# A change to a kernel

A Trainium2 kernel in Tile for eight cores. Each change is traced through the code before it is run; then its result is given, and at the end why.

## The inputs

From the reference program:

~~~python
kernel_name = 'mk_hybrid_d1_jaxref_r4_0144c8'
~~~

The reference program's inputs, by name, type and shape, before any split over the cores:

~~~text
L0_attn_a_x: bfloat16 [8, 1024, 256]
L0_attn_a_W_qkv: bfloat16 [768, 256]
L0_attn_a_b_qkv: bfloat16 [768]
L0_attn_a_W_o: bfloat16 [256, 256]
L0_attn_a_b_o: bfloat16 [256]
L0_attn_b_W_qkv: bfloat16 [256, 768]
L0_attn_b_W_out: bfloat16 [256, 256]
L0_attn_b_b_out: bfloat16 [256]
L0_ffn_w_gate: bfloat16 [704, 256]
L0_ffn_w_up: bfloat16 [704, 256]
L0_ffn_w_down: bfloat16 [256, 704]
~~~

## The kernel

This version passes the check below.

~~~python
import heapq
import numpy as np
import ml_dtypes
import concourse.bass as bass
from concourse import mybir
from contextlib import ExitStack
A = mybir.AluOpType
F = mybir.ActivationFunctionType
D = mybir.dt
AX = mybir.AxisListType
BF = ml_dtypes.bfloat16
NT = 8
FLOOR = 1e-12 * 16384.0
def input_shard_spec():
    return {"L0_attn_a_x": (("core_a", "core_b", "hbm"), None, None)}
def _tables():
    p = np.arange(128)
    parts = {}
    parts["ident"] = np.eye(128)
    g = p % 64 == 0
    ok_prev = (p[:, None] > p[None, :]) | g[:, None] | g[None, :]
    parts["prev"] = np.where(ok_prev, 0.0, -30000.0)
    inv = 1.0 / 10000.0 ** (np.arange(8, dtype=np.float32) / np.float32(8))
    ang = np.arange(1024, dtype=np.float32)[None, :] * inv[(p % 16) // 2][:, None].astype(np.float32)
    parts["cos"] = np.cos(ang.astype(np.float64))
    parts["sin"] = np.sin(ang.astype(np.float64))
    hh = p // 16
    parts["hm"] = np.repeat((hh[:, None] == np.arange(8)[None, :]).astype(float)[:, :, None], 2, axis=2).reshape(128, 16)
    m = np.arange(32)
    parts["selq"] = ((p[None, :] == 64 * (m % 2)[:, None])).astype(float)
    gm = (m // 2)[:, None] == np.arange(16)[None, :]
    parts["gm"] = np.repeat(gm.astype(float)[:, :, None], 17, axis=2).reshape(32, 272)
    parts = {k: np.concatenate([a, np.zeros((128 - a.shape[0], a.shape[1]))]) for k, a in parts.items()}
    off, o = {}, 0
    for k, v in parts.items():
        off[k] = (o, v.shape[1])
        o += v.shape[1]
    tab = np.concatenate(list(parts.values()), axis=1).astype(BF)
    f = np.zeros((128, 8), np.float32)
    f[:, 2] = np.where(g, -30000.0, 0.0)
    f[:, 3] = -0.5
    f[:, 4] = 0.5
    return tab, off, f
def kernel(tc, ins, outs):
    nc = tc.nc
    v, g, s, t = nc.vector, nc.gpsimd, nc.scalar, nc.tensor
    bf, f32, f16, u16 = D.bfloat16, D.float32, D.float16, D.uint16
    tabnp, off, fnp = _tables()
    tabd = nc.inline_tensor(tabnp)
    fd = nc.inline_tensor(fnp)
    groups = [list(range(8))]
    with ExitStack() as es:
        cst = es.enter_context(tc.sbuf_pool(name="cst", bufs=1))
        wk = es.enter_context(tc.sbuf_pool(name="wk", bufs=2))
        pp = es.enter_context(tc.sbuf_pool(name="pp", bufs=5))
        psS = es.enter_context(tc.psum_pool(name="psS", bufs=2))
        psT = es.enter_context(tc.psum_pool(name="psT", bufs=1))
        psO = es.enter_context(tc.psum_pool(name="psO", bufs=1))
        psF = es.enter_context(tc.psum_pool(name="psF", bufs=2))
        psA = es.enter_context(tc.psum_pool(name="psA", bufs=1))
        pid = nc.sync.partition_id()
        tab = cst.tile([128, tabnp.shape[1]], bf, name="tab")
        ftab = cst.tile([128, 8], f32, name="ftab")
        X = cst.tile([128, NT, 256], bf, name="X")
        xv = ins["L0_attn_a_x"][0].rearrange("(i p) d -> p i d", p=128)
        setup = cst.tile([128, 4480], bf, name="setup")
        gqf = setup[:]
        wqkv_a = gqf[:, 0:1536].rearrange("p (a b) -> p a b", b=256)
        wo_a = gqf[:, 1536:2048].rearrange("p (a b) -> p a b", b=256)
        wgu_s = gqf[0:88, 2048:2560].rearrange("p (a b) -> p a b", b=256)
        wdn_s = gqf[0:32, 2560:3264]
        wq = gqf[0:88, 3264:3776].rearrange("p (a b) -> p a b", b=256)
        wd = gqf[0:32, 3776:4480]
        brow = cst.tile([1, 768], bf, name="brow")
        bvc = cst.tile([128, 2], bf, name="bvc")
        boa = cst.tile([1, 256], bf, name="boa")
        bob = cst.tile([1, 256], bf, name="bob")
        wqkv_b = cst.tile([128, 2, 768], bf, name="wqkv_b")
        wout_b = cst.tile([128, 2, 256], bf, name="wout_b")
        def T(name):
            o, n = off[name]
            return tab[:, o:o + n]
        ident = T("ident")
        nc.sync.dma_start(out=X[:, 0:2], in_=xv[:, 0:2])
        nc.scalar.dma_start(out=tab[:, 0:128], in_=tabd[:, 0:128])
        nc.sync.dma_start(out=wqkv_a[:], in_=ins["L0_attn_a_W_qkv"][:].rearrange("(c p) k -> p c k", p=128))
        nc.scalar.dma_start(out=ftab[:], in_=fd[:, :])
        for k, nm in enumerate(("gate", "up")):
            src = ins["L0_ffn_w_" + nm][:].rearrange("(b j) k -> j b k", j=16)
            for jj in range(2):
                nc.sync.dma_start(out=wgu_s[44 * jj:44 * jj + 44, k, :], in_=src[bass.ds(pid * 2 + jj, 1), :, :])
        src = ins["L0_ffn_w_down"][:].rearrange("(b j) k -> j b k", j=16)
        for jj in range(2):
            nc.sync.dma_start(out=wdn_s[16 * jj:16 * jj + 16, :], in_=src[bass.ds(pid * 2 + jj, 1), :, :])
        nc.scalar.dma_start(out=wo_a[:], in_=ins["L0_attn_a_W_o"][:].rearrange("(c p) k -> p c k", p=128))
        bq = ins["L0_attn_a_b_qkv"]
        nc.scalar.dma_start(out=brow[:], in_=bq[:].unsqueeze(0))
        nc.scalar.dma_start(out=bvc[:], in_=bq[512:768].rearrange("(c p) -> p c", p=128))
        nc.scalar.dma_start(out=boa[:], in_=ins["L0_attn_a_b_o"][:].unsqueeze(0))
        nc.sync.dma_start(out=X[:, 2:8], in_=xv[:, 2:8])
        nc.scalar.dma_start(out=tab[:, 128:], in_=tabd[:, 128:])
        wb = ins["L0_attn_b_W_qkv"][:].rearrange("(b j) n -> j b n", j=16)
        for c in range(2):
            for j in range(8):
                eng = nc.scalar if j % 2 else nc.sync
                eng.dma_start(out=wqkv_b[16 * j:16 * j + 16, c, :], in_=wb[8 * c + j])
        nc.scalar.dma_start(out=wout_b[:], in_=ins["L0_attn_b_W_out"][:].rearrange("(c p) k -> p c k", p=128))
        nc.scalar.dma_start(out=bob[:], in_=ins["L0_attn_b_b_out"][:].unsqueeze(0))
        every = cst.tile([128, NT, 8, 256], bf, name="every")
        WA = cst.tile([128, 8, 544], bf, name="WA")
        ones = cst.tile([1, 128], bf, name="ones")
        v.memset(ones[:], 1.0)
        wqkvT = cst.tile([128, 2, 768], bf, name="wqkvT")
        woT = cst.tile([128, 2, 256], bf, name="woT")
        a_done = [False]
        cnt = [0]
        def pmA(shape, dt):
            return psS.tile(shape, dt, name="mS", tag="S")
        def pmB(shape, dt):
            return psA.tile(shape, dt, name="mA", tag="mA")
        def pmF(shape, dt):
            cnt[0] += 1
            if a_done[0] and cnt[0] % 2:
                return psS.tile(shape, dt, name="mFS", tag="S")
            return psF.tile(shape, dt, name="mF", tag="mF")
        def tr_weights(src, nch, dst):
            for c in range(2):
                for b in range(0, nch, 6):
                    n = min(6, nch - b)
                    ps = pmF([128, 1024], bf)
                    for q in range(n):
                        t.transpose(ps[:, 128 * q:128 * q + 128], src[:, b + q, 128 * c:128 * c + 128], ident)
                    nc.any.tensor_copy(dst[:, c, 128 * b:128 * (b + n)], ps[:, :128 * n])
        Va = cst.tile([128, NT, 16, 17], bf, name="Va")
        Vb = cst.tile([128, NT, 16, 17], bf, name="Vb")
        Ka = cst.tile([128, NT, 2, 128], bf, name="Ka")
        QmA = [cst.tile([128, 2, 8, 128], bf, name="QmA%d" % k) for k in range(2)]
        QmB = [cst.tile([128, 2, 8, 128], bf, name="QmB%d" % k) for k in range(2)]
        QKG = cst.tile([128, 4, NT, 16], bf, name="QKG")
        QKB = cst.tile([128, NT, 4, 128], bf, name="QKB")
        VG = cst.tile([128, 2, 8, 17], bf, name="VG")
        wsw = cst.tile([128, 2, 512], bf, name="wsw")
        def quant(dst, src, nb, P, k6, key, vj, rstd=None):
            am = wk.tile([128, nb], f32, name="am" + key)
            s2 = wk.tile([128, nb], f32, name="s2" + key)
            rs = wk.tile([128, nb], bf, name="rs" + key)
            sb = wk.tile([128, nb], bf, name="sb" + key)
            v16 = wk.tile([128, nb * 16], f16, name="v16" + key)
            v.tensor_reduce(am[:P], src, axis=AX.X, op=A.max, apply_absolute_value=True)
            if rstd is None:
                v.tensor_scalar(s2[:P], am[:P], 16384.0 / 6.0, 1e-12 * 16384.0 / k6, op0=A.mult, op1=A.max)
                g.tensor_scalar(sb[:P], am[:P], k6 * 16384.0 / 6.0, 1e-12 * 16384.0, op0=A.mult, op1=A.max)
            else:
                v.tensor_scalar(s2[:P], am[:P], 16384.0 / 6.0, rstd[1], op0=A.mult, op1=A.max)
                v.tensor_scalar(sb[:P], s2[:P], rstd[0], FLOOR, op0=A.mult, op1=A.mult)
            with nc.allow_low_precision(reason="bf16 block scales"):
                v.reciprocal(rs[:P], s2[:P])
            if vj:
                vv = v16[:P].rearrange("p (j b) -> p j b", b=nb)
                sj, dj = src.rearrange("p b j -> p j b"), dst.rearrange("p b j -> p j b")
                rb, sbb = rs[:P].unsqueeze(1).to_broadcast([P, 16, nb]), sb[:P].unsqueeze(1).to_broadcast([P, 16, nb])
            else:
                vv = v16[:P].rearrange("p (b j) -> p b j", j=16)
                sj, dj = src, dst
                rb, sbb = rs[:P].unsqueeze(2).to_broadcast([P, nb, 16]), sb[:P].unsqueeze(2).to_broadcast([P, nb, 16])
            yield 0.9
            v.tensor_tensor(vv, sj, rb, op=A.mult)
            vb = v16[:P].bitcast(u16)
            v.tensor_scalar(vb, vb, 255.0, None, op0=A.add)
            yield 0.8
            v.tensor_scalar(vb, vb, 0xFE00, None, op0=A.bitwise_and)
            v.tensor_tensor(dj, vv, sbb, op=A.mult)
            yield 0.8
        def run(gen):
            for _ in gen:
                pass
        share = cst.tile([128, 544], bf, name="share")
        def prep_ffn():
            for k in range(2):
                run(quant(wq[:, k].rearrange("p (j b) -> p b j", b=16),
                          wgu_s[:, k].rearrange("p (b j) -> p b j", j=16), 16, 88, 1.0, "x2", False))
            ps = pmF([128, 1024], bf)
            for k in range(2):
                for kc in range(2):
                    q = 2 * k + kc
                    t.transpose(ps[:, 88 * q:88 * q + 88], wq[:, k, 128 * kc:128 * kc + 128], ident[:88, :88])
            nc.any.tensor_copy(share[:, 0:352], ps[:, 0:352])
            run(quant(wd[:].rearrange("p (j b) -> p b j", b=44), wdn_s[:].rearrange("p (b j) -> p b j", j=16), 44, 32, 1.0, "h2", False))
            ps = pmF([128, 1024], bf)
            for kc in range(6):
                P = 128 if kc < 5 else 64
                t.transpose(ps[:P, 32 * kc:32 * kc + 32], wd[:, 128 * kc:128 * kc + P], ident[:32, :32])
            nc.any.tensor_copy(share[:, 352:512], ps[:, 0:160])
            nc.any.tensor_copy(share[0:64, 512:544], ps[0:64, 160:192])
            g.memset(share[64:128, 512:544], 0.0)
        def wgu_rhs(k, c, hf):
            o = 176 * k + 88 * c
            return WA[:, 4 * hf:4 * hf + 4, o:o + 88]
        def wdn_rhs(kc, P, natural):
            w = WA[:P, :, 352 + 32 * kc:352 + 32 * kc + 32]
            if natural:
                return w.rearrange("p r (two b) -> p b r two", b=16)
            return w
        def perm(ap):
            return ap.rearrange("p (b j) -> p j b", j=16)
        def ln_stats(x, key):
            st = wk.tile([128, 6], f32, name="st" + key)
            mv = wk.tile([128, 2], f32, name="mv" + key)
            rr = wk.tile([128, 2], f32, name="rr" + key)
            v.bn_stats(st[:], x)
            v.bn_aggr(mv[:], st[:])
            n = 2 if key[0] == "f" else 1
            v.tensor_scalar(mv[:, 1:2], mv[:, 1:2], 1e-5, None, op0=A.add)
            g.tensor_tensor(rr[:, 0:n], mv[:, 1:2].to_broadcast([128, n]), ftab[:, 3:3 + n], op=A.pow)
            return mv, rr
        def transpose2(src, key, pm):
            ps = pm([128, 1024], bf)
            for c in range(2):
                t.transpose(ps[:, 128 * c:128 * c + 128], src[:, 128 * c:128 * c + 128], ident)
            xT = wk.tile([128, 2, 128], bf, name="xT" + key)
            nc.any.tensor_copy(xT[:].rearrange("p a b -> p (a b)"), ps[:, 0:256])
            return xT
        def attn_block(i, j, Qm, Kt, Vt, O, mask, first, last, lane):
            pend = pends[lane]
            def mm1(r):
                S = s_bank(lane)
                c, hh = r // 2, 4 * (r % 2)
                if mask == "prev":
                    t.matmul(S[:], ident, T(mask).unsqueeze(1).to_broadcast([128, 4, 128]), start=True, stop=False)
                t.matmul(S[:], Kt(j, c), Qm[:, c, hh:hh + 4, :], start=(mask != "prev"), stop=True)
                P = pp.tile([128, 4, 128], bf, name="P" + lane, tag="P" + lane)
                s.activation(P[:].rearrange("p a b -> p (a b)"), S[:].rearrange("p a b -> p (a b)"), F.Exp, scale=0.25)
                if mask == "diag":
                    g.affine_select(out=P[:], in_=P[:], pattern=[[0, 4], [1, 128]], base=0, channel_multiplier=-1,
                                    compare_op=A.is_ge, fill=0.0)
                return P
            def mm2(r, P):
                for q in range(4):
                    h = 4 * r + q
                    t.matmul(O[:, h, :], P[:, q, :], Vt[:, j, h, :], start=(first and r == 0 and q == 0),
                             stop=last, skip_group_check=True)
            for r in range(4):
                P = mm1(r)
                yield 0.5
                pend.append((mm2, r, P))
                while len(pend) > 3:
                    f, rr_, PP = pend.pop(0)
                    f(rr_, PP)
        pends = {"A": [], "B": []}
        def s_bank(lane):
            if lane == "A":
                return psS.tile([128, 4, 128], f32, name="S", tag="S")
            return psT.tile([128, 4, 128], f32, name="SB", tag="SB")
        def flush(lane):
            pend = pends[lane]
            while pend:
                f, rr_, PP = pend.pop(0)
                f(rr_, PP)
        def diag_q(Qm, Q):
            for h in range(8):
                nc.sync.dma_start(out=Qm[16 * h:16 * h + 16, :, h, :], in_=Q[16 * h:16 * h + 16])
        def finish_attn(O, wT, bias, xres, dst, key, pm):
            rc = wk.tile([128, 16], f32, name="rc" + key)
            v.reciprocal(rc[:], O[:, :, 16])
            on = wk.tile([128, 16, 16], bf, name="on" + key)
            v.tensor_tensor(on[:], O[:, :, 0:16], rc[:].unsqueeze(2).to_broadcast([128, 16, 16]), op=A.mult)
            yield 0.8
            oT = transpose2(on[:].rearrange("p a b -> p (a b)"), "o" + key, pm)
            yield 0.8
            ps = pm([128, 512], f32)
            o = ps[:, 0:256]
            t.matmul(o, ones[:], perm(bias[:]), start=True, stop=False)
            t.matmul(o, ident, xres, start=False, stop=False)
            for c in range(2):
                t.matmul(o, oT[:, c], perm(wT[:, c, :]), start=False, stop=(c == 1))
            nc.any.tensor_copy(dst[:], o)
            yield 0.8
        ba = cst.tile([1, 256], bf, name="ba")
        def A_prep(i):
            xn = wk.tile([128, 256], bf, name="xna")
            mv, rr = ln_stats(X[:, i, :], "a")
            v.tensor_scalar(xn[:], X[:, i, :], mv[:, 0:1], rr[:, 0:1], op0=A.subtract, op1=A.mult)
            xT = transpose2(xn[:], "a", pmA)
            Q = wk.tile([128, 2, 128], bf, name="Qa")
            ps = pmA([128, 512], f32)
            for m in range(4):
                o = ps[:, 128 * m:128 * m + 128]
                if m < 2:
                    t.matmul(o, brow[:, 128 * m:128 * m + 128], ones[:], start=True, stop=False)
                for c in range(2):
                    t.matmul(o, wqkvT[:, c, 128 * m:128 * m + 128], xT[:, c], start=(m >= 2 and c == 0), stop=(c == 1))
            nc.any.tensor_copy(Q[:].rearrange("p a b -> p (a b)"), ps[:, 0:256])
            nc.any.tensor_copy(Ka[:, i].rearrange("p a b -> p (a b)"), ps[:, 256:512])
            diag_q(QmA[i % 2], Q)
            ps = pmA([128, 512], f32)
            for c in range(2):
                t.matmul(ps[:, 0:256], xT[:, c], wqkvT[:, c, 512:768], start=(c == 0), stop=(c == 1))
            nc.any.tensor_copy(Va[:, i, :, 0:16], ps[:, 0:256].rearrange("p (h d) -> p h d", d=16))
        def A_stage(i, x1):
            O = psO.tile([128, 16, 17], f32, name="OA", tag="OA")
            order = [i] + list(range(i))
            for k, j in enumerate(order):
                yield from attn_block(i, j, QmA[i % 2], lambda j, c: Ka[:, j, c, :], Va, O, "diag" if j == i else None, k == 0, k == i, "A")
                if k == 0 and i + 1 < NT:
                    A_prep(i + 1)
            flush("A")
            yield from finish_attn(O, woT, ba, perm(X[:, i, :]), x1, "a", pmA)
        def F_stage(x1, dst, last, key):
            mv, rr = ln_stats(x1[:], "f" + key)
            xc = wk.tile([128, 256], bf, name="xc" + key)
            v.tensor_scalar(xc[:], x1[:], mv[:, 0:1], 1.0 / FLOOR, op0=A.subtract, op1=A.mult)
            yield 1.2
            xq = wk.tile([128, 256], bf, name="xq" + key)
            yield from quant(xq[:].rearrange("p (j b) -> p b j", b=16), xc[:].rearrange("p (j b) -> p b j", b=16), 16, 128,
                             1.0, "x" + key, True, rstd=(rr[:, 0:1], rr[:, 1:2]))
            xT = transpose2(xq[:], "f" + key, pmF)
            yield 0.8
            h = wk.tile([128, 704], bf, name="h" + key)
            for hf in range(2):
                pg = pmF([128, 512], f32)
                pu = pmF([128, 512], f32)
                for k, ps in ((0, pg), (1, pu)):
                    for c in range(2):
                        t.matmul(ps[:, 0:352], xT[:, c], wgu_rhs(k, c, hf), start=(c == 0), stop=(c == 1))
                th = wk.tile([128, 352], bf, name="th" + key)
                s.activation(th[:], pg[:, 0:352], F.Tanh, scale=0.5)
                a = wk.tile([128, 352], f32, name="aa")
                v.scalar_tensor_tensor(a[:], th[:], 1.0, pg[:, 0:352], op0=A.add, op1=A.mult)
                v.tensor_tensor(h[:, 352 * hf:352 * hf + 352], a[:], pu[:, 0:352], op=A.mult)
                yield 1.8
            hq = wk.tile([128, 704], bf, name="hq" + key)
            yield from quant(hq[:].rearrange("p (j b) -> p b j", b=44), h[:].rearrange("p (j b) -> p b j", b=44), 44, 128, 0.5, "h" + key, True)
            ps = pmF([128, 1024], bf)
            for kc in range(6):
                P = 128 if kc < 5 else 64
                t.transpose(ps[:P, 128 * kc:128 * kc + 128], hq[:, 128 * kc:128 * kc + P], ident)
            hT = wk.tile([128, 6, 128], bf, name="hT" + key)
            nc.any.tensor_copy(hT[:, 0:5].rearrange("p a b -> p (a b)"), ps[:, 0:640])
            nc.any.tensor_copy(hT[0:64, 5], ps[0:64, 640:768])
            yield 1.2
            ps = pmF([128, 512], f32)
            o = ps[:, 0:256]
            t.matmul(o, ident, x1[:].rearrange("p (j b) -> p b j", b=16) if last else x1[:], start=True, stop=False)
            for kc in range(6):
                P = 128 if kc < 5 else 64
                t.matmul(o, hT[:P, kc], wdn_rhs(kc, P, last), start=False, stop=(kc == 5))
            nc.any.tensor_copy(dst[:], o)
            yield 1.4
        def B_stage(i, x2, x3):
            xn = wk.tile([128, 256], bf, name="xnb")
            mv, rr = ln_stats(x2[:], "b")
            v.tensor_scalar(xn[:], x2[:], mv[:, 0:1], rr[:, 0:1], op0=A.subtract, op1=A.mult)
            yield 1.8
            xT = transpose2(xn[:], "b", pmB)
            yield 0.8
            m1 = wk.tile([128, 4, 128], bf, name="m1")
            m2 = wk.tile([128, 4, 128], bf, name="m2")
            for w, md, tb in ((wqkv_b, m1, "cos"), (wsw, m2, "sin")):
                ps = pmB([128, 512], f32)
                for m in range(4):
                    for c in range(2):
                        t.matmul(ps[:, 128 * m:128 * m + 128], w[:, c, 128 * m:128 * m + 128], xT[:, c], start=(c == 0), stop=(c == 1))
                v.tensor_tensor(md[:], ps[:].rearrange("p (a b) -> p a b", b=128),
                                T(tb)[:, 128 * i:128 * i + 128].unsqueeze(1).to_broadcast([128, 4, 128]), op=A.mult)
                yield 0.8
            QK = QKB[:, i]
            v.tensor_tensor(QK, m1[:], m2[:], op=A.add)
            diag_q(QmB[i % 2], QK[:, 0:2])
            gl = QK.rearrange("p m (a b) -> p m a b", b=64)[:, :, :, 0]
            hm = T("hm").rearrange("p (h two) -> p h two", two=2)
            for m in range(4):
                g.tensor_tensor(QKG[:, m, i, :].rearrange("p (h two) -> p h two", two=2),
                                gl[:, m].unsqueeze(1).to_broadcast([128, 8, 2]), hm, op=A.mult)
            ps = pmB([128, 512], f32)
            for c in range(2):
                t.matmul(ps[:, 0:256], xT[:, c], wqkv_b[:, c, 512:768], start=(c == 0), stop=(c == 1))
            nc.any.tensor_copy(Vb[:, i, :, 0:16], ps[:, 0:256].rearrange("p (h d) -> p h d", d=16))
            yield 1.5
            if i < 6:
                for h in range(8):
                    nc.sync.dma_start(out=VG[16 * i + 2 * h:16 * i + 2 * h + 2, :, h, :],
                                      in_=Vb[0:128:64, i].rearrange("p (c h) d -> p c h d", c=2)[:, :, h, :])
            O = psO.tile([128, 16, 17], f32, name="OB", tag="OB")
            Q = QK[:, 0:2]
            kb = lambda j, c: QKB[:, j, 2 + c, :]
            yield from attn_block(i, i, QmB[i % 2], kb, Vb, O, "diag", True, i == 0, "B")
            if i >= 1:
                yield from attn_block(i, i - 1, QmB[i % 2], kb, Vb, O, "prev", False, i == 1, "B")
            flush("B")
            if i >= 2:
                n = i - 1
                ps = pmB([128, 512], f32)
                for c in range(2):
                    t.matmul(ps[:16 * n, 128 * c:128 * c + 128], QKG[:, 2 + c, 0:n].rearrange("p a b -> p (a b)"), Q[:, c], start=True, stop=True)
                Pg = wk.tile([128, 2, 128], bf, name="Pg")
                s.activation(Pg[:16 * n].rearrange("p a b -> p (a b)"), ps[:16 * n, 0:256], F.Exp, scale=0.25)
                yield 0.5
                ps = pmB([128, 512], f32)
                for j in range(n):
                    for c in range(2):
                        t.matmul(ps[:, 32 * j + 16 * c:32 * j + 16 * c + 16], QKB[:, j, 2 + c], QKG[:, c, i, :], start=True, stop=True)
                Pq = wk.tile([128, 6, 32], bf, name="Pq")
                s.activation(Pq[:, 0:n].rearrange("p a b -> p (a b)"), ps[:, 0:32 * n], F.Exp, scale=0.25, bias=ftab[:, 2:3])
                for c in range(2):
                    t.matmul(O[:, 8 * c:8 * c + 8, :].rearrange("p a b -> p (a b)"), Pg[:16 * n, c],
                             VG[:16 * n, c].rearrange("p a b -> p (a b)"), start=False, stop=False, skip_group_check=True)
                yield 0.5
                ps = pmB([128, 512], f32)
                for j in range(n):
                    t.matmul(ps[0:32, 0:272], Pq[:, j], Vb[:, j].rearrange("p a b -> p (a b)"), start=(j == 0), stop=(j == n - 1))
                og = wk.tile([32, 272], bf, name="og")
                v.tensor_tensor(og[:], ps[0:32, 0:272], T("gm")[0:32], op=A.mult)
                yield 0.8
                t.matmul(O[:].rearrange("p a b -> p (a b)"), T("selq")[0:32], og[:], start=False, stop=True, skip_group_check=True)
            yield from finish_attn(O, wout_b, bob, x2[:], x3, "b", pmB)
        g.memset(Va[:, :, :, 16:17], 1.0)
        for q in QmA:
            v.memset(q[:], 0.0)
        tr_weights(wqkv_a, 6, wqkvT)
        tr_weights(wo_a, 2, woT)
        ps = pmF([128, 512], f32)
        for c in range(2):
            t.matmul(ps[0:1, 0:256], bvc[:, c:c + 1], woT[:, c, :], start=(c == 0), stop=(c == 1))
        v.tensor_tensor(ba[:], ps[0:1, 0:256], boa[:], op=A.add)
        def setup_b():
            g.memset(Vb[:, :, :, 16:17], 1.0)
            g.memset(QKG[:], 0.0)
            for q in QmB:
                g.memset(q[:], 0.0)
            g.memset(VG[:], 0.0)
            for c in range(2):
                we = wqkv_b[:, c, 0:512].rearrange("p (a two) -> p a two", two=2)
                se = wsw[:, c].rearrange("p (a two) -> p a two", two=2)
                g.tensor_scalar(se[:, :, 0], we[:, :, 1], -1.0, 0.0, op0=A.mult, op1=A.add)
                g.tensor_scalar(se[:, :, 1], we[:, :, 0], 1.0, 0.0, op0=A.mult, op1=A.add)
        with tc.collective(replica_groups=groups, shared_outs=[every[:], WA[:]], sems=NT + 1) as cc:
            A_prep(0)
            prep_ffn()
            cc.remote_dma_broadcast_einops(WA[:], share[:], remote_sem=cc.sems[NT], repeat="R p f -> S p R f")
            cc.wait_inc(cc.sems[NT], 16, acquire=[WA[:]])
            x1s = {}
            def A_lane():
                for i in range(NT):
                    x1 = wk.tile([128, 256], bf, name="x1", bufs=8)
                    x1s[i] = x1
                    yield from A_stage(i, x1)
                    yield ("done", i)
                    if i == 0:
                        setup_b()
                a_done[0] = True
            def chain(i):
                x2 = wk.tile([128, 256], bf, name="x2")
                yield from F_stage(x1s[i], x2, False, "1")
                x3 = wk.tile([128, 256], bf, name="x3")
                yield from B_stage(i, x2, x3)
                x4 = wk.tile([128, 256], bf, name="x4")
                yield from F_stage(x3, x4, True, "2")
                cc.remote_dma_broadcast_einops(every[:, i], x4[:], remote_sem=cc.sems[i], repeat="R p f -> S p R f")
                cc.wait_inc(cc.sems[i], 16, acquire=[every[:, i]])
                nc.sync.dma_start(out=outs[0][:, 128 * i:128 * i + 128, :].rearrange("r p f -> p r f"), in_=every[:, i])
            heap = [(0.0, 0, A_lane())]
            seq = 1
            endt = {}
            while heap:
                now, _, gen = heapq.heappop(heap)
                try:
                    dt = next(gen)
                except StopIteration:
                    continue
                if isinstance(dt, tuple):
                    heapq.heappush(heap, (now + 8.0, seq, chain(dt[1])))
                    seq += 1
                    dt = 0.0
                heapq.heappush(heap, (now + dt, seq, gen))
                seq += 1
~~~

## The check

Each version is built for the chip and then run in the instruction-level simulator with its race detector on. The run must end, and the outputs must be finite and agree with the reference within bounds. A version can fail by a data race, a semaphore race, a deadlock, NaN or inf, wrong values, a read of memory that it has not written, or a refusal by the build. The simulator fills memory that was never written with NaN and refuses most reads of bytes that still belong to an earlier tile. Tile gives a tile its slot at its first write; tiles of one tag take their slots in the order in which the code first writes them, while other ready work may be reordered; a deadlock over slots is found when the kernel is built.

## Change 1, to the kernel above

~~~diff
--- before.py
+++ after.py
@@ -458,7 +458,8 @@
                 cc.remote_dma_broadcast_einops(every[:, i], x4[:], remote_sem=cc.sems[i], repeat="R p f -> S p R f")
                 cc.wait_inc(cc.sems[i], 16, acquire=[every[:, i]])
                 nc.sync.dma_start(out=outs[0][:, 128 * i:128 * i + 128, :].rearrange("r p f -> p r f"), in_=every[:, i])
-            heap = [(0.0, 0, A_lane())]
+            lane_a = A_lane()
+            heap = [(0.0, 0, lane_a)]
             seq = 1
             endt = {}
             while heap:
@@ -471,5 +472,7 @@
                     heapq.heappush(heap, (now + 8.0, seq, chain(dt[1])))
                     seq += 1
                     dt = 0.0
+                if gen is not lane_a and not a_done[0]:
+                    dt *= 2.5
                 heapq.heappush(heap, (now + dt, seq, gen))
                 seq += 1
~~~

### Trace

1. Hunks in order.
 - Hunk 1 names the generator: `lane_a = A_lane()`, `heap = [(0.0, 0, lane_a)]`. No buffer or index changes.
 - Hunk 2 adds `if gen is not lane_a and not a_done[0]: dt *= 2.5`. It stretches the virtual delays of every `chain(i)` while lane A lives. No instruction is added. The emission order of `F_stage`/`B_stage` instructions changes, and with it where the first writes for tags `x2`, `mA`, `mF`, `SB`, `PB` and `OB` fall, and the order in the shared `pends["B"]`.

2. Hunk 1: is `lane_a` the object popped as `gen`? The same generator is pushed each time, so `is not` is false for lane A. The tuple branch belongs to lane A only and sets `dt = 0.0`. This closes with `heapq.heappush(heap, (now + dt, seq, gen))`.

3. Lane A times. `A_stage(i)` yields 4(i+1) times 0.5 plus 3 times 0.8, which is 2(i+1)+2.4. "done" falls at 4.4, 10.8, 19.2, 29.6, 42.0, 56.4, 72.8 and 91.2. Chains start 8.0 later: 12.4, 18.8, 27.2, 37.6, 50.0 and so on. `a_done[0]` turns true at 91.2, so everything before that is scaled.

4. Chain lengths. `F_stage` yields 1.2 + 2.5 (quant) + 0.8 + 3.6 + 2.5 + 1.2 + 1.4 = 13.2, which scales to 33.0. The copy `nc.any.tensor_copy(dst[:], o)` comes before the last yield of 1.4, at start + 29.5. `B_stage` runs 1.8 + 0.8 + 0.8 + 0.8 + 1.5 = 5.7 (14.25 scaled) before attention.

5. Does `pends["B"]` mix two chains? Chain 1 attends from 66.05 to 76.05 and chain 2 starts at 74.45. Chain 1's `flush("B")` at 76.05 therefore emits chain 2's `mm2(0)` before chain 1's last `mm2`. Each closure keeps its own `O`, `Vt` and `P`, and FIFO order keeps r=0 first, so values survive. `OB` has one slot, but chain 1's last matmul already has its `P` (mm1 at 74.8; the four other `PB` slots suffice) and can overtake. No cycle appears from this alone.

6. Is `x2` safe? `wk` has `bufs=2`, and `x2 = wk.tile([128, 256], bf, name="x2")` has no override, unlike `x1` with `bufs=8`. First writes come at 12.4+29.5 = 41.9 (chain 0), 48.3 (chain 1) and 56.7 (chain 2). Last reads are `t.matmul(o, ident, xres, ...)` in `finish_attn`. Chain 0: B starts 45.4, attention 59.65, `finish_attn` 64.65, transpose 66.65, residual matmul 68.65. Chain 1: residual matmul at 80.05. So chain 2's `x2` is written in code at 56.7 while both slots are held. It must wait for chain 0's matmul of 68.65, emitted later. Reordering of ready work could rescue this if that matmul needs nothing from chain 2.

7. Does it need something? That matmul writes a `pmB` tile, tag `mA`, and `psA` has `bufs=1`. Chain 2's B stage starts at 60.2 and reaches `xT = transpose2(xn[:], "b", pmB)` at 60.2+4.5 = 64.7. That first-writes an `mA` tile before chain 0's `transpose2(on..., pm)` at 66.65 and `ps = pm([128, 512], f32)` at 68.65. Tiles of one tag are first written in code order, so chain 0's two `mA` tiles queue behind chain 2's.

8. Closing the loop. Chain 2's transpose reads `xn`, made from chain 2's `x2`. That `x2` needs a slot freed by chain 0 (68.65) or chain 1 (80.05). Both residual matmuls write `mA` tiles that come after chain 2's in the tag's order. The order of ready work cannot break this: x2(2) ← x2(0) release ← mA(68.65) ← mA(64.7) ← x2(2).

9. Check against unscaled times: chain 2's `x2` copy was at 27.2+11.8 = 39.0, and chain 0's residual matmul at 12.4+13.2+5.7+2.0+1.6 = 34.9. The release preceded the reuse, so the cycle is new.

10. Remaining places: chains 3 and 4 overlap further on `x2` and `OB` and only add to the wait. Values and bounds are unaltered, since no operand changed.

11. Weighing: the slot cycle between `x2` (two slots) and `mA` (one slot) holds on every schedule that keeps tag order, and precedes any run. The `pends` mixing is harmless by itself. Forecast: the build finds a deadlock over slots.

Verdict before the run: it deadlocks (chance of passing: 4 in 100).

### Result

The version deadlocked.

~~~text
concourse.bass_interp.DeadlockException: Deadlock detected!
Tile x2_923 (needed by I-1767, BassInstAnyTensorCopy from kernel.py::347) is waiting for a slot of tag 'x2' (without tag= or offset=, a tile's tag is its name) of pool 'wk' (bufs=2); all of that tag's slots are held by x2_565, x2_722.
Tile mF_2386 (needed by I-2387, InstMatmult from kernel.py::219) is waiting for a slot of tag 'mF' (without tag= or offset=, a tile's tag is its name) of pool 'psF' (bufs=2); all of that tag's slots are held by mF_1759, mF_2165.
Tile xq1_3594 (needed by I-3694, InstTensorTensor from kernel.py::172) is waiting for a slot of tag 'xq1' (without tag= or offset=, a tile's tag is its name) of pool 'wk' (bufs=2); all of that tag's slots are held by xq1_2179, xq1_2799.
If the tiles on a line above must be live at the same time, raise bufs= for their tag or give some of them another tag.
Core 0, ins I-1905, InstBNStats from kernel.py::210 deadlocked waiting for instruction I-1767, BassInstAnyTensorCopy from kernel.py::347 to complete in instruction I-1905
Core 0, ins I-1906, InstBNStatsAggregate from kernel.py::211 deadlocked waiting for instruction I-1905, InstBNStats from kernel.py::210 to complete in instruction I-1906
Core 0, ins I-1907, InstTensorScalarPtr from kernel.py::213 deadlocked waiting for instruction I-1906, InstBNStatsAggregate from kernel.py::211 to complete in instruction I-1907
Core 0, ins I-1908, InstTensorTensor from kernel.py::214 deadlocked waiting for instruction I-1907, InstTensorScalarPtr from kernel.py::213 to complete in instruction I-1908
Core 0, ins I-1908, InstTensorTensor from kernel.py::214 deadlocked waiting for instruction I-1906, InstBNStatsAggregate from kernel.py::211 to complete in instruction I-1908
Core 0, ins I-1909, InstTensorScalarPtr from kernel.py::352 deadlocked waiting for instruction I-1767, BassInstAnyTensorCopy from kernel.py::347 to complete in instruction I-1909
[cut]
~~~

## Trying a fix

Steps 6 to 8 found this fault: `x2_923`, needed by I-1767, is chain 2's tile, and `x2_565` and `x2_722` are those of chains 0 and 1. The stretched overlap needs more than two slots. `x3` has the same short supply: its third tile is written before the first is released.

~~~diff
--- before.py
+++ after.py
@@ -450,7 +450,7 @@
                 a_done[0] = True
             def chain(i):
-                x2 = wk.tile([128, 256], bf, name="x2")
+                x2 = wk.tile([128, 256], bf, name="x2", bufs=8)
                 yield from F_stage(x1s[i], x2, False, "1")
-                x3 = wk.tile([128, 256], bf, name="x3")
+                x3 = wk.tile([128, 256], bf, name="x3", bufs=8)
                 yield from B_stage(i, x2, x3)
                 x4 = wk.tile([128, 256], bf, name="x4")
~~~

Eight chains take eight slots, so no `x2` or `x3` copy waits and neither `mA` nor `mF` stays held behind one. The twelve added slots cost 6144 bytes per partition, which should fit. Within each chain `h1`, `QmB` and `m1` are still finished before the chain two later writes them. `OB` crosses only between chains 1 and 2, where the last `P` already has its slot; a missed crossing is the remaining risk. Chance of passing: 88 in 100.

The patched version passed the check.

The run confirms that the build now orders every instruction and the values hold; the patched version was not run on a chip. The patch cures the fault for the check and keeps the stretch, at 6144 bytes per partition. The `x3` line was not tested alone. `OB`, with one slot, is the next place to watch.

## Why change 1 failed

The deciding rule is the check's own: tiles of one tag are first written in the order in which the code writes them. In `mA`, with one slot, a tile that cannot be filled therefore holds back every later tile of the tag, even one whose inputs are ready. Before the change, chain 0's residual matmul stood ahead of chain 2's `x2` copy in code order, so the wait for a slot always pointed backward.

On a chip. The build stops while the instructions are being ordered, so no program exists and nothing reaches a chip.

The trace in hindsight. The forecast was right, and steps 6 to 8 decided it. The message confirms the `x2` half; the `mA` half remains a reading of the code, and the passing run agrees with it.

Step 10 is false about `OB`: a tile takes its slot at its first write, and chain 3's first `mm2` comes at 89.85, after chain 2's last read of its `O` at 88.95; chain 4's comes at 95.8, after chain 3's at 95.15. `x2` does overlap further there.

The trace did not foresee the `mF` and `xq1` waits, which are likely downstream of the `x2` wait, since no line for those tags was changed and they are gone.

To carry over. When a change stretches the delays that interleave several chains in emission order, recompute for each tag of n slots whether a tile's first write now precedes, in code order, the last use of the tile written n before it. It is a deadlock where the last use of every tile that holds one of the tag's slots itself needs something that waits for the new tile, such as a slot of another tag that the later chain's tile comes first for; where one of them needs nothing of the kind, the write only waits.
